# A change to a kernel

A Trainium2 kernel in raw Bass. Each change is traced through the code before it is run; then its result is given, and at the end why.

## The inputs

From the reference program:

~~~python
kernel_name = 'mk_cond_resid_d4_seqx_r8_2f5918'
~~~

The reference program's inputs, by name, type and shape:

~~~text
x: float32 [32, 32, 256]
itok_Bx257_0_4111: int32 [32, 257]
itok_B_37_3939: int32 [32]
itok_B_1_198: int32 [32]
itok_B_0_7: int32 [32]
fside_8xS_0: float32 [8, 32]
L0_cond_Wq: float32 [256, 256]
L0_cond_Wk: float32 [128, 256]
L0_cond_Wv: float32 [128, 256]
L0_cond_Wo: float32 [256, 256]
L0_cond_q_norm_scale: float32 [32]
L0_cond_k_norm_scale: float32 [32]
L0_cond_k_blocks: float32 [4112, 4, 16, 32]
L0_cond_v_blocks: float32 [4112, 4, 16, 32]
L1_cond_weights: float32 [200, 32, 32]
L2_cond_weights: float32 [8, 32, 32]
L3_cond_Wg: float32 [256, 1024]
L3_cond_Wu: float32 [256, 1024]
L3_cond_Wd: float32 [1024, 256]
L3_cond_Ag: float32 [8, 256, 16]
L3_cond_Bg: float32 [8, 16, 1024]
L3_cond_Au: float32 [8, 256, 16]
L3_cond_Bu: float32 [8, 16, 1024]
L3_cond_Ad: float32 [8, 1024, 16]
L3_cond_Bd: float32 [8, 16, 256]
~~~

## The kernel

This version passes the check below. Parts that the changes do not touch are left out, as marked.

~~~python
from contextlib import ExitStack
import concourse.bass as bass
import numpy as np
from concourse import mybir
F32 = mybir.dt.float32
F16 = mybir.dt.float16
F32R = mybir.dt.float32r
I32 = mybir.dt.int32
ALU = mybir.AluOpType
ACT = mybir.ActivationFunctionType
AX = mybir.AxisListType
P = 128
B, T, D = 32, 32, 256
H, G, HD = 8, 4, 32
GS = H // G
HALF = HD // 2
BLOCK, WINDOW = 16, 128
NBLK = 257
CACHE_BLOCKS = 16 * NBLK
GB = P // T
NG = B // GB
NPAIR = NG // 2
KD = D // P
SPAN = WINDOW + T
SLOTS = 12
BT = 8
NT = B // BT
BP = BT * SLOTS
BACK = WINDOW // BLOCK
WS = 3
NW = B * WS
KV = 2 * G * HD
BELEMS = G * BLOCK * HD
OLD_ROWS = B * SLOTS * BLOCK
NEW_ROWS = B * T
TILE_ROWS = BP * BLOCK
FF = 1024
NF = FF // P
NR = 128
RANK = 16
SCALE = 256.0 ** -0.5
EPS = 1e-6
THETA = 10000.0
BIG = 2.0 ** 100
TWO_PI = 2.0 * np.pi
PI_PARTS = (6.28125, 0.0019350051879882812, 3.019915981956753e-07)
MAGIC = 1.5 * 2.0 ** 23
PAIR_TOK = 2 * P
JOB = 4 * G * HD
def layout(fields):
    at, where = 0, {}
    for name, n in fields:
        where[name] = (at, at + n)
        at += n
    return where, at
# ... lines 56 to 63 left out
    def put(arr, where, name, v):
        lo, hi = where[name]
        arr[:, lo:hi] = v
# ... lines 67 to 94 left out
    put(c, C32, "wrt_b", s == np.arange(NW)[None, :] // WS)
    put(c, C32, "of_len", np.concatenate([s // GB == np.arange(NG)[None, :], s // BT == np.arange(NT)[None, :],
                                          np.ones((B, 1)), np.eye(B)], axis=1))
    g = np.arange(GB * NG)[None, :]
    put(c, C32, "group", s == (g % NG) * GB + g // NG)
    return a, b, c
FFN_PIECES = (["lora"] + [f"{k}{f}" for f in range(NF) for k in ("gate", "up")]
              + ["down00", "down01", "down10", "down11", "down_lora", "tail"])
STAGES = ["kt", "scores", "pt", "pv", "wo", "mix1", "mix2", "xt"]
LOOP_ORDER = (
    ["lora", "gate0", "up0", "gate1", "up1", ("kt", 0), "gate2", ("scores", 0), "up2", "gate3", "up3", "gate4",
     ("pt", 0), "up4", "gate5", ("pv", 0), "up5", ("wo", 0), "gate6", ("mix1", 0), "up6", ("mix2", 0), "gate7",
     ("xt", 0), ("kt", 1), "up7", ("scores", 1), "down00", "down01", "down10", ("pt", 1), "down11",
     ("pv", 1), "down_lora", ("wo", 1), ("mix1", 1), "tail", ("mix2", 1), ("xt", 1)])
START_ORDER = (
    [("kt", 0), ("kt", 1), ("move", 2), ("load", 3), ("scores", 0), ("scores", 1), ("winner", 1), ("split", "a"),
     ("pt", 0), ("pt", 1), ("winner", 2), ("move", 3), ("split", "gu0"), ("winner", 3), ("rows", 1),
     ("pv", 0), ("pv", 1), ("split", "gu1"), ("wo", 0), ("wo", 1), ("split", "b"), ("mix1", 0), ("mix1", 1),
     ("mix2", 0), ("mix2", 1), ("xt", 0), ("xt", 1)])
FIRST_ORDER = (
    [("use", "a"), "lora", ("use", "b"), ("use", "gu0"), "gate0", "up0", "gate1", "up1", ("split", "ad"), ("place", 1),
     "gate2", "up2", ("split", "d"), ("split", "bd"), "gate3", "up3", ("use", "gu1"), "gate4", "up4", ("kt", 0),
     "gate5", ("scores", 0), "up5", "gate6", "up6", ("pt", 0), "gate7", ("pv", 0), "up7", ("wo", 0), ("use", "d"),
     "down00", ("mix1", 0), "down01", ("mix2", 0), "down10", ("xt", 0), ("kt", 1), "down11", ("scores", 1),
     ("use", "ad"), "down_lora", ("pt", 1), ("use", "bd"), "tail", ("pv", 1), ("wo", 1), ("mix1", 1), ("mix2", 1),
     ("xt", 1)])
SPLITS = {"a": "pool", "gu0": "dve", "gu1": "dve", "b": "pool", "ad": "pool", "d": "pool", "bd": "pool"}
JOBS = [("k", 0), ("k", 4), ("q", 0), ("q", 2), ("q", 4), ("q", 6)]
POOL_JOBS = 3
def build(nc, x, table, lens, cond, subj, side, Wq, Wk, Wv, Wo, qs, ks, kb, vb, w1, w2,
          Wg, Wu, Wd, Ag, Bg, Au, Bu, Ad, Bd, c128, c96, c32, out):
    ctx = ExitStack()
    with ctx:
        def sb(name, shape, dt=F32):
            return ctx.enter_context(nc.sbuf_tensor(name, shape, dt))
        def share(*layers):
            sizes, made = [], []
            for layer in layers:
                with ExitStack() as inner:
                    made.append([inner.enter_context(nc.sbuf_tensor(name, shape, dt)) for name, shape, dt in layer])
                sizes.append(sum(-(-int(np.prod(shape[1:])) * (2 if dt == F16 else 4) // 32) * 8
                                 for _, shape, dt in layer))
            sb(f"place_of_{layers[0][0][0]}", [P, max(sizes)])
            return made
        def sem(name):
            return ctx.enter_context(nc.semaphore(name))
        kv_rows = nc.dram_tensor("kv_rows", (OLD_ROWS + NEW_ROWS, KV), F32, kind="Internal").ap()
        row_table = nc.dram_tensor("row_table", (B, SLOTS * BLOCK), F32, kind="Internal").ap()
        mix_rows = nc.dram_tensor("mix_rows", (2, B, T * T), F32, kind="Internal").ap()
# ... lines 144 to 148 left out
        def c1(name):
            return k128[:, C128[name][0]:C128[name][1]]
        def c9(name):
            return k96[:, C96[name][0]:C96[name][1]]
        def c3(name):
            return k32[:, C32[name][0]:C32[name][1]]
# ... lines 155 to 181 left out
        WEIGHTS = {"a": (a_raw[:, :], a_high[:, :], a_low[:, :]), "b": (b_raw[:, :], b_high[:, :], b_low[:, :]),
# ... lines 183 to 202 left out
        adapt = sb("adapt", [NR, B])
# ... lines 204 to 235 left out
        winner = sb("winner", [BP, NT * BLOCK])
        won = sb("won", [BP, NT * BLOCK])
        rows = sb("rows", [BP, NT * BLOCK])
# ... lines 239 to 248 left out
        R = range(2)
# ... lines 250 to 252 left out
        k_t = [sb(f"k_t{r}", [P, GB, SPAN]) for r in R]
# ... lines 254 to 268 left out
        x3_t = sb("x3_t", [P, KD, 2, P])
        xf_high = sb("xf_high", [P, KD * PAIR_TOK], F32R)
        xf_low = sb("xf_low", [P, KD * PAIR_TOK], F32R)
# ... lines 272 to 281 left out
        bank = [ctx.enter_context(nc.psum_tensor(f"bank{n}", [P, 512], F32)) for n in range(8)]
# ... lines 283 to 345 left out
        kt_psum = sem("kt_psum")
        far_kt_ready = sem("far_kt_ready")
        near_kt_ready = sem("near_kt_ready")
# ... lines 349 to 369 left out
        x3t_ready = sem("x3t_ready")
        xfhigh_ready = sem("xfhigh_ready")
        xf_ready = sem("xf_ready")
# ... lines 373 to 383 left out
        lowdraw_ready = sem("lowdraw_ready")
        lowdhigh_ready = sem("lowdhigh_ready")
        lowd_ready = sem("lowd_ready")
        down_psum = sem("down_psum")
        y_ready = sem("y_ready")
        y_out = sem("y_out")
        def over(ap, axis, n):
            ap = ap.unsqueeze(axis)
            shape = list(ap.shape)
            shape[axis] = n
            return ap.broadcast_to(shape)
        LOW_BANKS, HIGH_BANKS = bank[0:4], bank[4:8]
        FFN_BANKS = bank[4:8]
        SCORE = slice(0, 2 * SPAN)
        block = ctx.enter_context(nc.Block())
        def blocks_of(table, t0, t1):
            v = table.rearrange("(t b) (j o) -> (b j) t o", t=NT, o=BLOCK)[:, t0:t1, :]
            return v.rearrange("p t o -> p (t o)") if t1 - t0 == 1 else v
        def blocks_of_rows(t0, t1):
            v = rows[:, t0 * BLOCK:t1 * BLOCK]
            return v if t1 - t0 == 1 else v.rearrange("p (t o) -> p t o", o=BLOCK)
        @block.sync
        def _(sp):
# ... lines 407 to 419 left out
            def new_rows(i):
                sp.wait_ge(vk_ready, 2 * i + 2)
                sp.wait_ge(job_done, i + 1)
                lo = TILE_ROWS + 4 * i * P
                sp.dma_start(kv_rows[lo:lo + 4 * P, :].rearrange("(g p) c -> p g c", p=P),
                             new_kv[:, 4 * i:4 * i + 4, :]).then_inc(new_out, 16)
            def block_rows(t):
                sp.wait_ge(k_moved, t + 1)
                sp.wait_ge(v_moved, t + 1)
                lo = t * TILE_ROWS + (NEW_ROWS if t else 0)
                sp.dma_start(kv_rows[lo:lo + TILE_ROWS, :].rearrange("(p o) c -> p (o c)", o=BLOCK),
                             kv_blk[:, :, :].rearrange("p o c -> p (o c)")).then_inc(blk_out, 16)
            def rows_out_to_table(t0, t1):
                sp.wait_ge(rows_ready, 1 if t0 == 0 else 2)
                sp.dma_start(blocks_of(row_table, t0, t1), blocks_of_rows(t0, t1)).then_inc(rows_out, 16)
            def rows_back(t1):
                sp.wait_ge(rows_out, 16 if t1 == 1 else 32)
                sp.dma_start(row_b[0:t1 * BT, :], row_table[0:t1 * BT, :]).then_inc(rows_in, 16)
            block_rows(0)
# ... lines 439 to 443 left out
            sp.wait_ge(kv_in[1], 16 * (GB + 1))
            for a, src in enumerate((Ag, Au)):
                for k in range(KD):
                    at = (a * KD + k) * NR
                    sp.dma_start(a_raw[:, at:at + NR].rearrange("p (n r) -> p n r", r=RANK),
                                 src[:, k * P:(k + 1) * P, :].rearrange("n p r -> p n r")).then_inc(w_in["a"], 16)
            sp.wait_ge(job_done, len(JOBS))
            sp.wait_ge(q_ready, NT)
            sp.wait_ge(qt_psum, NT)
            for a, src in enumerate((Bg, Bu)):
                sp.dma_start(b_raw[:, a * FF:(a + 1) * FF], src.rearrange("n r f -> (n r) f")).then_inc(w_in["b"], 16)
            block_rows(2)
            for a, src in enumerate((Wg, Wu)):
                sp.dma_start(gu_raw[:, a * KD:(a + 1) * KD, :], src.rearrange("(k p) f -> p k f", p=P)
                             ).then_inc(w_in["gu"], 16)
            block_rows(3)
            rows_out_to_table(1, NT)
            sp.dma_start(d_raw[:, :].rearrange("p (k d) -> p k d", k=NF), Wd.rearrange("(k p) f -> p k f", p=P)
                         ).then_inc(w_in["d"], 16)
            rows_back(NT)
            for k in range(NF):
                sp.dma_start(ad_raw[:, k * NR:(k + 1) * NR].rearrange("p (n r) -> p n r", r=RANK),
                             Ad[:, k * P:(k + 1) * P, :].rearrange("n p r -> p n r")).then_inc(w_in["ad"], 16)
            sp.dma_start(bd_raw[:, :], Bd.rearrange("n r f -> (n r) f")).then_inc(w_in["bd"], 16)
            def store(m):
                for r in R:
                    sp.wait_ge(y_ready, 2 * m + r + 1)
                    sp.dma_start(out[bass.ds(m * 2 * GB + GB * r, GB), :, :].rearrange("s t d -> (s t) d"),
                                 xs[:, bass.ds(2 * m + r, 1), :].rearrange("p a d -> p (a d)")).then_inc(y_out, 16)
# ... lines 473 to 475 left out
        SPLIT_AT = {name: n + 1 for n, name in enumerate(SPLITS)}
        LOADS = {"a": 2 * KD, "b": 2, "gu0": 2, "gu1": 2, "ad": NF, "d": 1, "bd": 1}
        def take_low(eng, name):
            eng.wait_ge(high_ready, SPLIT_AT[name])
            raw, high, low = WEIGHTS[name]
            eng.tensor_tensor(low, raw, high.bitcast(F32), ALU.subtract).then_inc(split_ready[name], 1)
        @block.gpsimd
        def _(pool):
# ... lines 484 to 491 left out
            def load_blocks(t):
                for dst, src, seen, done in ((k_raw, kb, k_moved, k_in), (v_raw, vb, v_moved, v_in)):
                    if t:
                        pool.wait_ge(seen, t)
                    pool.indirect_dma_start(dst[:, :], None, src.rearrange("n g o d -> n (g o d)"),
                                            bass.IndirectOffsetOnAxis(ap=blk_i[:, t:t + 1], axis=0)).then_inc(done, 16)
# ... lines 498 to 521 left out
            load_blocks(1)
            def prepare(n, r, pair):
                table_rows = kv_rows if pair is not None else kv_rows[0:TILE_ROWS + NEW_ROWS, :]
                if pair is not None:
                    pool.wait_ge(kv_in[r], pair * (GB + 1) * 16)
                pool.tensor_copy(idx[r][:, 0:GB], far_i[:, bass.ds(GB * n, GB)]).then_inc(idx_ready, 1)
                pool.tensor_copy(idx[r][:, GB:GB + 1], near_i[:, bass.ds(n, 1)]).then_inc(idx_ready, 1)
# ... lines 529 to 539 left out
            def spread_q(n, r):
                for h in range(GS):
                    src = q_t[:, bass.ds(n, 1), h, :].rearrange("p a (s t) -> p (a s) t", s=GB)
                    pool.tensor_tensor(q_bd[r][:, :, :, h, :], over(src, 2, 2),
                                       over(over(c1("pair"), 1, GB), 3, T), ALU.mult).then_inc(qbd_ready, 1)
            def spread_w(n, r):
                for w in range(2):
                    src = mix_w[:, w, bass.ds(n, 1), :].rearrange("p a d -> p (a d)")
                    pool.tensor_tensor(w_mix[r][:, w, :, :], over(src, 1, GB), over(c1("sample"), 2, T),
                                       ALU.mult).then_inc(wmix_ready, 1)
# ... lines 550 to 560 left out
            def keep(n, r):
                pool.wait_ge(x3_ready, n + 1)
                pool.tensor_copy(xs[:, bass.ds(n, 1), :].rearrange("p a d -> p (a d)"), x3[r][:, :]).then_inc(x3_kept, 1)
# ... lines 564 to 602 left out
        def _(act):
# ... lines 604 to 615 left out
            def square(j):
                kind, g = JOBS[j]
                ng, src = (4, k_in_f) if kind == "k" else (2, q_in_f)
                if j:
                    act.wait_ge(ssum_ready, j)
                if kind == "q":
                    act.wait_ge(q_ready, g // 2 + 1)
                act.activation(sq[:, :], src[:, g:g + ng, :].rearrange("p t c -> p (t c)"), ACT.Square
                               ).then_inc(sq_ready, 1)
            def root(j):
                act.wait_ge(meansq_ready, j + 1)
                act.activation(rms[:, :], meansq[:, :], ACT.Sqrt).then_inc(rms_ready, 1)
            def take_q(i):
                act.wait_ge(q_psum, i + 1)
                act.copy(q_in_f[:, 2 * i:2 * i + 2, :].rearrange("p t c -> p (t c)"), bank[(5, 6, 1, 2)[i]][:, :]
                         ).then_inc(q_ready, 1)
            def move_k(t):
                act.wait_ge(k_in, 16 * (t + 1))
                if t:
                    act.wait_ge(blk_out, 16 * t)
                act.copy(kv_blk[:, :, 0:G * HD].rearrange("p o (g d) -> p o g d", d=HD),
                         k_raw[:, :].rearrange("p (g o d) -> p o g d", g=G, d=HD)).then_inc(k_moved, 1)
            def take_qt(i):
                act.wait_ge(qt_psum, i + 1)
                act.copy(q_t[:, 2 * i:2 * i + 2, :, :].rearrange("p g h t -> p (g h t)"), bank[3 + i % 2][:, :]
                         ).then_inc(qt_ready, 1)
            def take_vk(i):
                act.wait_ge(vk_psum, i + 1)
                src = bank[1 + i][:, :].rearrange("p (t c) -> p t c", t=2)
                act.copy(new_kv[:, 2 * i:2 * i + 2, G * HD:KV], src[:, :, 0:G * HD])
                act.copy(k_in_f[:, 2 * i:2 * i + 2, :], src[:, :, G * HD:KV]).then_inc(vk_ready, 1)
            take_vk(0)
            take_vk(1)
# ... lines 649 to 684 left out
            def attention(stage, n, r, b, pair):
                first = isinstance(pair, int) and pair == 0
                if stage == "kt":
                    act.wait_ge(kt_psum, n + 1)
                    act.copy(k_t[r][:, :, 0:P], b[0][:, :].rearrange("p (s i) -> p s i", s=GB)).then_inc(far_kt_ready, 1)
                elif stage == "scores":
                    for half in range(2):
                        act.wait_ge(ntop_ready, 2 * n + half + 1)
                        for j in range(4 * half, 4 * half + 4):
                            v = prob[r][:, j // 2, j % 2, :]
                            last = act.activation(v, v, ACT.Exp, bias=ntop[r][:, j:j + 1], scale=SCALE,
                                                  accum_out=den[r][:, j:j + 1])
                        last.then_inc(exp_ready, 1)
                elif stage == "pt":
                    act.wait_ge(pfar_psum, 2 * n + 1)
                    act.copy(p_far[r][:, 0:2, :].rearrange("p s c -> p (s c)"), b[2][:, :]).then_inc(pfar0_ready, 1)
                elif stage == "pv":
                    act.wait_ge(o_psum, n + 1)
                    act.copy(o_t[r][:, :, :, :].rearrange("p h s t -> p s h t"),
                             b[1][:, 0:2 * P].rearrange("p (s h t) -> p s h t", s=GB, h=GS)).then_inc(o_ready, 1)
                elif stage == "xt":
                    act.wait_ge(x3t_psum, n + 1)
                    act.copy(x3_t[:, :, r, :], b[0][:, 0:2 * P].rearrange("p (k t) -> p k t", k=KD)
                             ).then_inc(x3t_ready, 1)
            def take_high(name):
                act.wait_ge(w_in[name[0:2] if name in ("gu0", "gu1") else name], 16 * LOADS[name])
                if name in ("gu0", "gu1"):
                    act.wait_ge(v_moved, NT)
                    act.wait_ge(k_moved, NT)
                if name in ("b", "d"):
                    act.wait_ge(blk_out, 16 * NT)
                act.copy(WEIGHTS[name][1], WEIGHTS[name][0]).then_inc(high_ready, 1)
            def h_high_part(m, f):
                act.wait_ge(hf_ready, NF * m + f + 1)
                act.copy(h_high[:, f, :], hf[f % 2][:, :]).then_inc(hhigh_ready, 1)
            def ffn(piece, m):
                if piece == "lora":
                    act.wait_ge(x3t_ready, 2 * m + 2)
                    act.copy(xf_high[:, :], x3_t[:, :, :, :].rearrange("p k r t -> p (k r t)")
                             ).then_inc(xfhigh_ready, 1)
                elif piece == "up0":
                    act.wait_ge(lowraw_ready, m + 1)
                    act.copy(low_high[:, :], low_raw[:, :]).then_inc(lowhigh_ready, 1)
                if piece.startswith("up"):
                    f = int(piece[2:])
                    act.wait_ge(gu_psum, NF * m + f + 1)
                    act.activation(th[f % 3][:, :], FFN_BANKS[f % 3][:, 0:PAIR_TOK], ACT.Tanh,
                                   scale=0.5).then_inc(tanh_ready, 1)
                    if f:
                        h_high_part(m, f - 1)
                elif piece == "down00":
                    h_high_part(m, NF - 1)
                elif piece == "down_lora":
                    act.wait_ge(lowdraw_ready, m + 1)
                    act.copy(lowd_high[:, :], lowd_raw[:, :]).then_inc(lowdhigh_ready, 1)
            def steps(order, m, pair):
                first_pair = order is START_ORDER
                for step in order:
                    if isinstance(step, str):
                        ffn(step, m)
                    elif step[0] == "split":
                        take_high(step[1])
                    elif step[0] == "move":
                        move_k(step[1])
                    elif step[0] in STAGES:
                        stage, r = step
                        attention(stage, 2 * m + 2 + r, r, HIGH_BANKS if first_pair and r else LOW_BANKS, pair)
# ... lines 752 to 758 left out
        def _(dve):
            count = [0]
            def then(ins):
                count[0] += 1
                ins.then_inc(vector_order, 1)
                dve.wait_ge(vector_order, count[0])
# ... lines 765 to 799 left out
            dve.wait_ge(w_psum, 2)
            dve.tensor_copy(w_vkq[:, :, KV:], bank[6][:, :].rearrange("p (k c) -> p k c", k=KD)).then_inc(w_ready, 1)
            def writers():
                then(dve.tensor_copy(wr_i[:, :], len_all[0:BP, NG + NT:NG + NT + 1]))
# ... lines 804 to 812 left out
            def writer_blocks():
                dve.wait_ge(blk_in, 16 * NT)
                then(dve.tensor_copy(blk_f[:, :], blk_i[:, :]))
                dve.tensor_tensor(wid_sel[:, :, :], over(c9("writer"), 1, NT), over(blk_f[:, :], 2, BT * WS),
                                  ALU.mult).then_inc(widsel_ready, 1)
            def take_w_o():
                dve.wait_ge(w_psum, 3)
                dve.tensor_copy(w_o[:, :, :].rearrange("p h d -> p (h d)"), bank[7][:, :]).then_inc(w_ready, 1)
            def small_tables():
                then(dve.tensor_scalar(thresh[:, :], len_all[:, 16:16 + B], -BIG, BIG * WINDOW, ALU.mult, ALU.add))
                then(dve.tensor_scalar(adapt[:, :], len_all[:, 48:48 + B], c1("adapter"), None, ALU.is_equal))
                for k in range(4):
                    then(dve.tensor_scalar(bits_i[:, k:k + 1], len_i[:, :], k, 1, ALU.logical_shift_right,
                                           ALU.bitwise_and))
                then(dve.tensor_copy(bits[:, :], bits_i[:, :]))
            def move_v(t):
                dve.wait_ge(v_in, 16 * (t + 1))
                if t:
                    dve.wait_ge(blk_out, 16 * t)
                dve.tensor_copy(kv_blk[:, :, G * HD:KV].rearrange("p o (g d) -> p o g d", d=HD),
                                v_raw[:, :].rearrange("p (g o d) -> p o g d", g=G, d=HD)).then_inc(v_moved, 1)
            def norm_rope(j):
                kind, g = JOBS[j]
                n, nh, ng, src = (0, G, 4, k_in_f) if kind == "k" else (1, H, 2, q_in_f)
                dve.wait_ge(sq_ready, j + 1)
                dve.tensor_reduce(ssum[:, :], sq[:, :].rearrange("p (a d) -> p a d", d=HD), AX.X, ALU.add
                                  ).then_inc(ssum_ready, 1)
                dve.wait_ge(ssum_ready, j + 1)
                dve.tensor_scalar(meansq[:, :], ssum[:, :], 1.0 / HD, EPS, ALU.mult, ALU.add).then_inc(meansq_ready, 1)
                if kind == "k":
                    dve.wait_ge(vk_ready, g // 2 + 2)
                else:
                    dve.wait_ge(q_ready, g // 2 + 1)
                x4 = src[:, g:g + ng, :].rearrange("p t (h d) -> p t h d", d=HD)
                s4 = sin_x[:, :].rearrange("p (t h d) -> p t h d", t=ng, d=HD)
                for a in range(2):
                    mine, other = slice(a * HALF, (a + 1) * HALF), slice((1 - a) * HALF, (2 - a) * HALF)
                    then(dve.tensor_tensor(s4[:, :, :, mine], x4[:, :, :, other],
                                           over(rope_s[:, n, g:g + ng, mine], 2, nh), ALU.mult))
                if j < POOL_JOBS:
                    dve.wait_ge(cos_ready, j + 1)
                else:
                    then(dve.tensor_tensor(cos_x[:, :].rearrange("p (t h d) -> p t h d", t=ng, d=HD), x4,
                                           over(rope_c[:, n, g:g + ng, :], 2, nh), ALU.mult))
                then(dve.tensor_tensor(sin_x[:, :], sin_x[:, :], cos_x[:, :], ALU.add))
                dve.wait_ge(rms_ready, j + 1)
                then(dve.reciprocal(rstd[:, :], rms[:, :]))
                r4 = rstd[:, :].rearrange("p (t h) -> p t h", t=ng)
                if kind == "k":
                    last = dve.tensor_tensor(new_kv[:, g:g + 4, 0:G * HD].rearrange("p t (h d) -> p t h d", d=HD),
                                             s4, over(r4, 3, HD), ALU.mult)
                else:
                    if g:
                        dve.wait_ge(qt_psum, g // 2)
                    for h in range(GS):
                        last = dve.tensor_tensor(q_rot[:, :, h, :].rearrange("p t (g d) -> p t g d", d=HD),
                                                 sin_x[:, :].rearrange("p (t g h d) -> p t g h d", t=2, h=GS, d=HD)
                                                 [:, :, :, h, :],
                                                 over(r4.rearrange("p t (g h) -> p t g h", h=GS)[:, :, :, h], 3, HD),
                                                 ALU.mult)
                last.then_inc(job_done, 1)
                dve.wait_ge(job_done, j + 1)
            def find_winners(t):
                then(dve.tensor_scalar(same[:, :], wid_all[:, :], blk_f[:, t:t + 1], None, ALU.is_equal))
                then(dve.tensor_tensor(cand[:, :, :], wr_all[:, :, :], over(same[:, :], 1, BLOCK), ALU.mult))
                then(dve.tensor_reduce(winner[:, t * BLOCK:(t + 1) * BLOCK], cand[:, :, :], AX.X, ALU.max))
            def number_rows(t0, t1):
                c = slice(t0 * BLOCK, t1 * BLOCK)
                own = c9("own")[:, c]
                then(dve.tensor_scalar(won[:, c], winner[:, c], 0.0, None, ALU.is_gt))
                then(dve.scalar_tensor_tensor(winner[:, c], winner[:, c], float(TILE_ROWS - 1), own, ALU.add,
                                              ALU.subtract))
                then(dve.tensor_tensor(winner[:, c], winner[:, c], won[:, c], ALU.mult))
                dve.tensor_tensor(rows[:, c], winner[:, c], own, ALU.add).then_inc(rows_ready, 1)
            def shift_rows(ns):
                width = SLOTS * BLOCK
                for k in (3, 2, 1, 0):
                    width -= 1 << k
                    then(dve.tensor_tensor(row_d[0:ns, 0:width], row_b[0:ns, 1 << k:width + (1 << k)],
                                           row_b[0:ns, 0:width], ALU.subtract))
                    last = dve.scalar_tensor_tensor(row_b[0:ns, 0:width], row_d[0:ns, 0:width], bits[0:ns, k:k + 1],
                                                    row_b[0:ns, 0:width], ALU.mult, ALU.add)
                    if k:
                        then(last)
                last.then_inc(shift_ready, 1)
# ... lines 898 to 926 left out
            dve.tensor_copy(far_i[:, 0:BT], bank[0][:, 0:BT]).then_inc(place_ready, 1)
            dve.tensor_copy(near_i[:, 0:2], bank[0][:, B:B + 2]).then_inc(place_ready, 1)
            dve.tensor_copy(bias[:, :], bank[0][:, B + NG:B + 2 * NG]).then_inc(place_ready, 1)
            norm_rope(3)
            norm_rope(4)
            move_v(1)
            norm_rope(5)
            def row(ap, n):
                return ap[:, bass.ds(n, 1), :].rearrange("p a d -> p (a d)")
            def attention(stage, n, r, b, pair):
                first = isinstance(pair, int) and pair == 0
                if stage == "kt":
                    for s in range(GB):
                        last = dve.scalar_tensor_tensor(mask[r][:, s, :], c1("posbig"),
                                                        thresh[:, bass.ds(GB * n + s, 1)], c1("hide"),
                                                        ALU.subtract, ALU.min)
                    last.then_inc(mask_ready, 1)
                    dve.wait_ge(kt_psum, n + 1)
                    dve.tensor_copy(k_t[r][:, :, P:SPAN], b[1][:, 0:P].rearrange("p (s i) -> p s i", s=GB)
                                    ).then_inc(near_kt_ready, 1)
                elif stage == "scores":
                    dve.wait_ge(mask_ready, n + 1)
                    for half in range(2):
                        dve.wait_ge(scores_psum, 2 * n + half + 1)
                        dve.nop(nofuse=True)
                        for j in range(4 * half, 4 * half + 4):
                            s = (j // 2) % 2
                            last = dve.tensor_tensor_reduce(
                                prob[r][:, j // 2, j % 2, :], b[(2, 0)[half] + j % 2][:, s * SPAN:(s + 1) * SPAN],
                                mask[r][:, j // 2, :], 1.0, -3.0e38, ALU.add, ALU.max, top[r][:, j:j + 1])
                        last.then_inc(top_ready, 1)
                        dve.wait_ge(top_ready, 2 * n + half + 1)
                        q = slice(4 * half, 4 * half + 4)
                        dve.tensor_scalar(ntop[r][:, q], top[r][:, q], -SCALE, None, ALU.mult).then_inc(ntop_ready, 1)
                    for half in range(2):
                        dve.wait_ge(exp_ready, 2 * n + half + 1)
                        q = slice(4 * half, 4 * half + 4)
                        dve.reciprocal(rden[r][:, q], den[r][:, q]).then_inc(rden_ready, 1)
                elif stage == "pt":
                    dve.wait_ge(pfar_psum, 2 * n + 2)
                    dve.tensor_copy(p_far[r][:, 2:4, :].rearrange("p s c -> p (s c)"), b[3][:, :]
                                    ).then_inc(pfar1_ready, 1)
                    dve.wait_ge(pnear_psum, n + 1)
                    dve.tensor_tensor(p_near[r][:, :, :], over(b[0][:, 0:2 * P], 1, GB),
                                      over(c1("sample"), 2, 2 * P), ALU.mult).then_inc(pnear_ready, 1)
                elif stage == "wo":
                    dve.wait_ge(wo_psum, n + 1)
                    dve.tensor_tensor(x1[r][:, :], b[0][:, 0:D], row(xs, n), ALU.add).then_inc(x1_ready, 1)
                elif stage == "mix1":
                    dve.wait_ge(mix1_psum, n + 1)
                    dve.tensor_tensor(x2[r][:, :], b[2][:, 0:D], x1[r][:, :], ALU.add).then_inc(x2_ready, 1)
                elif stage == "mix2":
                    dve.wait_ge(mix2_psum, n + 1)
                    dve.wait_ge(x2_ready, n + 1)
                    if not first:
                        dve.wait_ge(x3_kept, n - 1)
                    dve.scalar_tensor_tensor(x3[r][:, :], b[3][:, 0:D], bias[:, bass.ds(n, 1)], x2[r][:, :],
                                             ALU.add, ALU.add).then_inc(x3_ready, 1)
            def h_low_part(m, f):
                dve.wait_ge(hhigh_ready, NF * m + f + 1)
                dve.tensor_tensor(h_low[:, f, :], hf[f % 2][:, :], h_high[:, f, :].bitcast(F32), ALU.subtract
                                  ).then_inc(h_ready, 1)
            def h_whole(m, f):
                b = FFN_BANKS[f % 3]
                at = NF * m + f + 1
                dve.wait_ge(tanh_ready, at)
                dve.scalar_tensor_tensor(gs[f % 2][:, :], th[f % 3][:, :], 1.0, b[:, 0:PAIR_TOK], ALU.add,
                                         ALU.mult).then_inc(gs_ready, 1)
                dve.wait_ge(gs_ready, at)
                dve.scalar_tensor_tensor(hf[f % 2][:, :], b[:, PAIR_TOK:], 0.5, gs[f % 2][:, :], ALU.mult,
                                         ALU.mult).then_inc(hf_ready, 1)
            def ffn(piece, m):
                if piece == "lora":
                    dve.wait_ge(xfhigh_ready, m + 1)
                    dve.tensor_tensor(xf_low[:, :], x3_t[:, :, :, :].rearrange("p k r t -> p (k r t)"),
                                      xf_high[:, :].bitcast(F32), ALU.subtract).then_inc(xf_ready, 1)
                    dve.wait_ge(low_psum, m + 1)
                    for a in range(2):
                        last = dve.tensor_tensor(
                            low_raw[:, a * PAIR_TOK:(a + 1) * PAIR_TOK].rearrange("p (s t) -> p s t", t=T),
                            FFN_BANKS[3][:, a * PAIR_TOK:(a + 1) * PAIR_TOK].rearrange("p (s t) -> p s t", t=T),
                            over(adapt[:, bass.ds(2 * GB * m, 2 * GB)], 2, T), ALU.mult)
                    last.then_inc(lowraw_ready, 1)
                if piece == "up0":
                    dve.wait_ge(lowhigh_ready, m + 1)
                    dve.tensor_tensor(low_low[:, :], low_raw[:, :], low_high[:, :].bitcast(F32), ALU.subtract
                                      ).then_inc(low_ready, 1)
                if piece.startswith("up"):
                    f = int(piece[2:])
                    h_whole(m, f)
                    if f:
                        h_low_part(m, f - 1)
                elif piece == "down00":
                    h_low_part(m, NF - 1)
                elif piece == "down_lora":
                    dve.wait_ge(lowd_psum, m + 1)
                    dve.tensor_tensor(lowd_raw[:, :].rearrange("p (s t) -> p s t", t=T),
                                      FFN_BANKS[0][:, 0:PAIR_TOK].rearrange("p (s t) -> p s t", t=T),
                                      over(adapt[:, bass.ds(2 * GB * m, 2 * GB)], 2, T), ALU.mult
                                      ).then_inc(lowdraw_ready, 1)
                    dve.wait_ge(lowdhigh_ready, m + 1)
                    dve.tensor_tensor(lowd_low[:, :], lowd_raw[:, :], lowd_high[:, :].bitcast(F32), ALU.subtract
                                      ).then_inc(lowd_ready, 1)
                elif piece == "tail":
                    for r in R:
                        dve.wait_ge(down_psum, 2 * m + r + 1)
                        dve.wait_ge(x3_kept, 2 * m + r + 1)
                        dve.tensor_tensor(row(xs, 2 * m + r), FFN_BANKS[3 - r][:, 0:D], row(xs, 2 * m + r), ALU.add
                                          ).then_inc(y_ready, 1)
            def steps(order, m, pair):
                first_pair = order is START_ORDER
                for step in order:
# ... lines 1039 to 1042 left out
                    elif step[0] == "rows":
                        number_rows(1, NT)
                    elif step[0] == "split" and SPLITS[step[1]] == "dve":
                        take_low(dve, step[1])
                    elif step[0] == "move":
                        move_v(step[1])
                    elif step[0] == "place":
                        dve.wait_ge(rows_in, 32)
                        shift_rows(B)
                        dve.wait_ge(place_psum, 2)
                        dve.tensor_copy(far_i[:, BT:B], bank[0][:, BT:B]).then_inc(place_ready, 1)
                        dve.tensor_copy(near_i[:, 2:NG], bank[0][:, B + 2:B + NG]).then_inc(place_ready, 1)
                    elif step[0] in STAGES:
                        stage, r = step
                        attention(stage, 2 * m + 2 + r, r, HIGH_BANKS if first_pair and r else LOW_BANKS, pair)
            steps(START_ORDER, -1, 0)
# ... lines 1059 to 1064 left out
        def _(pe):
# ... lines 1066 to 1088 left out
            def turn_w_o():
                pe.wait_ge(wo_in, 64)
                for h in range(GS):
                    for a in range(2):
                        last = pe.transpose(bank[7][:, h * D + a * P:h * D + (a + 1) * P], wo_raw[:, a, h, :], ident)
                last.then_inc(w_psum, 1)
            def project(i, dst, cols, done):
                for t in range(2):
                    for k in range(KD):
                        last = pe.matmul(bank[dst][:, t * D:(t + 1) * D], x_t[:, k, 2 * i + t, :], w_vkq[:, k, cols],
                                         start=(k == 0), stop=(k == KD - 1))
                last.then_inc(done, 1)
# ... lines 1101 to 1122 left out
            def turn_q(i):
                pe.wait_ge(job_done, 3 + i)
                if i >= 2:
                    pe.wait_ge(qt_ready, i - 1)
                for t in range(2):
                    for h in range(GS):
                        last = pe.transpose(bank[3 + i % 2][:, (t * GS + h) * P:(t * GS + h + 1) * P],
                                            q_rot[:, t, h, :], ident)
                last.then_inc(qt_psum, 1)
            def place(ns, with_bias):
                n = ns // GB
                pe.transpose(bank[0][:, 0:ns], row_b[0:ns, 0:P], ident[0:ns, 0:ns])
# ... lines 1135 to 1152 left out
            def attention(stage, n, r, b, pair):
                first = isinstance(pair, int) and pair == 0
                if stage == "kt":
                    pe.wait_ge(kv_in[r], (pair + 1) * (GB + 1) * 16)
                    if first:
                        pe.wait_ge(qt_ready, NT)
                    else:
                        pe.wait_ge(x3t_ready, n)
                    for s in range(GB):
                        pe.transpose(b[0][:, s * P:(s + 1) * P], far[r][:, s, 0:G * HD], ident)
                    pe.transpose(b[1][:, 0:P], near[r][:, 0:G * HD], ident).then_inc(kt_psum, 1)
                elif stage == "scores":
                    pe.wait_ge(far_kt_ready, n + 1)
                    pe.wait_ge(near_kt_ready, n + 1)
                    pe.wait_ge(qbd_ready, 2 * n + 2)
                    for half in range(2):
# ... lines 1169 to 1210 left out
                elif stage == "mix2":
                    pe.wait_ge(x2_ready, n + 1)
                    pe.matmul(b[3][:, 0:D], w_mix[r][:, 1, :, :].rearrange("p s d -> p (s d)"), x2[r][:, :],
                              start=True, stop=True).then_inc(mix2_psum, 1)
                elif stage == "xt":
                    pe.wait_ge(x3_ready, n + 1)
                    if not first:
                        pe.wait_ge(xf_ready, pair)
                    for k in range(KD):
                        last = pe.transpose(b[0][:, k * P:(k + 1) * P], x3[r][:, k * P:(k + 1) * P], ident)
                    last.then_inc(x3t_psum, 1)
            def product(dst, w, x, start, stop):
                for n, (a, b) in enumerate(((0, 0), (0, 1), (1, 0))):
                    last = pe.matmul(dst, w[a], x[b], start=start and n == 0, stop=stop and n == 2)
                return last
            def base_product(a, f):
                for k in range(KD):
                    product(FFN_BANKS[f % 3][:, a * PAIR_TOK:(a + 1) * PAIR_TOK],
                            [w[:, a, k, f * P:(f + 1) * P] for w in w_gu], [x[:, k, :] for x in m_xf], k == 0, False)
            def ffn(piece, m):
                if piece == "lora":
                    pe.wait_ge(xf_ready, m + 1)
                    for a in range(2):
                        for k in range(KD):
                            last = product(FFN_BANKS[3][:, a * PAIR_TOK:(a + 1) * PAIR_TOK],
                                           [w[:, a, k, :] for w in w_a], [x[:, k, :] for x in m_xf],
                                           k == 0, k == KD - 1)
                    last.then_inc(low_psum, 1)
                elif piece.startswith("gate") or piece.startswith("up"):
                    a = int(piece.startswith("up"))
                    f = int(piece[-1])
                    if piece == "gate0":
                        for n in range(3):
                            base_product(0, n)
                        pe.wait_ge(low_ready, m + 1)
                    elif a == 0 and f >= 3:
                        pe.wait_ge(hf_ready, NF * m + f - 2)
                        base_product(0, f)
                    elif a:
                        base_product(1, f)
                    last = product(FFN_BANKS[f % 3][:, a * PAIR_TOK:(a + 1) * PAIR_TOK],
                                   [w[:, a, f * P:(f + 1) * P] for w in w_b], [x[:, a, :] for x in m_low], False, True)
                    if a:
                        last.then_inc(gu_psum, 1)
                elif piece == "down_lora":
                    pe.wait_ge(h_ready, NF * m + NF)
                    for k in range(NF):
                        last = product(FFN_BANKS[0][:, 0:PAIR_TOK], [w[:, k, :] for w in w_ad],
                                       [x[:, k, :] for x in m_h], k == 0, k == NF - 1)
                    last.then_inc(lowd_psum, 1)
                elif piece == "tail":
                    for r in R:
                        for k in range(NF - 2, NF):
                            down(r, k)
                    pe.wait_ge(lowd_ready, m + 1)
                    for r in R:
                        product(FFN_BANKS[3 - r][:, 0:D], [x[:, r * P:(r + 1) * P] for x in m_lowd],
                                w_bd, False, True).then_inc(down_psum, 1)
                else:
                    r, third = int(piece[4]), int(piece[5])
                    if r == 0:
                        pe.wait_ge(h_ready, NF * m + 3 * third + 3)
                    for k in range(3 * third, 3 * third + 3):
                        down(r, k)
            def down(r, k):
                product(FFN_BANKS[3 - r][:, 0:D], [x[:, k, r * P:(r + 1) * P] for x in m_h],
                        [w[:, k, :] for w in w_d], k == 0, False)
            def steps(order, m, pair):
                first_pair = order is START_ORDER
                for step in order:
# ... lines 1281 to 1284 left out
                    elif step[0] == "place":
                        pe.wait_ge(shift_ready, 2)
                        pe.wait_ge(x3t_ready, 2)
                        place(B, False)
                        pe.wait_ge(place_ready, 5)
# ... lines 1290 to 1298 left out
NAMES = [("x", "x"), ("itok_Bx257_0_4111", "table"), ("itok_B_37_3939", "lens"), ("itok_B_1_198", "cond"),
# ... lines 1300 to 1304 left out
def kernel(**inputs):
# ... lines 1306 to 1309 left out
    def give(name, a):
        a = np.ascontiguousarray(a)
        arrays[f"in_{name}"] = a
        args[name] = nc.dram_tensor(f"in_{name}", a.shape, mybir.dt.from_np(a.dtype), kind="ExternalInput").ap()
# ... lines 1314 to 1317 left out
    args["out"] = nc.dram_tensor("out", (B, T, D), F32, kind="ExternalOutput").ap()
# ... lines 1319 to 1322 left out
~~~

## The check

Each version is built for the chip and then run in the instruction-level simulator with its race detector on. The run must end, and the outputs must be finite and agree with the reference within bounds. A version can fail by a data race, a semaphore race, a deadlock, NaN or inf, wrong values, a read of memory that it has not written, or a refusal by the build. The simulator fills memory that was never written with NaN and refuses most reads of bytes that still belong to an earlier tile.

## Change 1, to the kernel above

~~~diff
--- before.py
+++ after.py
@@ -98,27 +98,27 @@
     g = np.arange(GB * NG)[None, :]
     put(c, C32, "group", s == (g % NG) * GB + g // NG)
     return a, b, c
-FFN_PIECES = (["lora"] + [f"{k}{f}" for f in range(NF) for k in ("gate", "up")]
+FFN_PIECES = (["lora", "adapt"] + [f"{k}{f}" for f in range(NF) for k in ("gate", "up")]
               + ["down00", "down01", "down10", "down11", "down_lora", "tail"])
-STAGES = ["kt", "scores", "pt", "pv", "wo", "mix1", "mix2", "xt"]
+STAGES = ["kt", "scores", "pt", "pv", "wo", "mix1", "mix2", "xt", "xf"]
 LOOP_ORDER = (
-    ["lora", "gate0", "up0", "gate1", "up1", ("kt", 0), "gate2", ("scores", 0), "up2", "gate3", "up3", "gate4",
-     ("pt", 0), "up4", "gate5", ("pv", 0), "up5", ("wo", 0), "gate6", ("mix1", 0), "up6", ("mix2", 0), "gate7",
-     ("xt", 0), ("kt", 1), "up7", ("scores", 1), "down00", "down01", "down10", ("pt", 1), "down11",
-     ("pv", 1), "down_lora", ("wo", 1), ("mix1", 1), "tail", ("mix2", 1), ("xt", 1)])
+    ["lora", "adapt", "gate0", "up0", "gate1", "up1", ("kt", 0), "gate2", "up2", ("scores", 0), "gate3", "up3",
+     "gate4", "up4", ("pt", 0), "gate5", "up5", ("pv", 0), "gate6", ("wo", 0), "up6", ("kt", 1), ("mix1", 0),
+     "gate7", ("mix2", 0), "up7", ("xt", 0), ("scores", 1), "down00", ("xf", 0), "down01", "down10", "down11",
+     ("pt", 1), "down_lora", ("pv", 1), ("wo", 1), ("mix1", 1), ("mix2", 1), ("xt", 1), ("xf", 1), "tail"])
 START_ORDER = (
-    [("kt", 0), ("kt", 1), ("move", 2), ("load", 3), ("scores", 0), ("scores", 1), ("winner", 1), ("split", "a"),
-     ("pt", 0), ("pt", 1), ("winner", 2), ("move", 3), ("split", "gu0"), ("winner", 3), ("rows", 1),
-     ("pv", 0), ("pv", 1), ("split", "gu1"), ("wo", 0), ("wo", 1), ("split", "b"), ("mix1", 0), ("mix1", 1),
-     ("mix2", 0), ("mix2", 1), ("xt", 0), ("xt", 1)])
+    [("kt", 0), ("kt", 1), ("move", 2), ("load", 3), ("scores", 0), ("scores", 1), ("split", "a"),
+     ("pt", 0), ("pt", 1), ("move", 3), ("winner", 2), ("winner", 3), ("rows", 1), ("pv", 0), ("pv", 1), ("wo", 0),
+     ("wo", 1), ("split", "gu0"), ("mix1", 0), ("mix1", 1), ("split", "gu1"), ("mix2", 0), ("mix2", 1), ("split", "b"),
+     ("xt", 0), ("xt", 1), ("xf", 0), ("xf", 1)])
 FIRST_ORDER = (
-    [("use", "a"), "lora", ("use", "b"), ("use", "gu0"), "gate0", "up0", "gate1", "up1", ("split", "ad"), ("place", 1),
-     "gate2", "up2", ("split", "d"), ("split", "bd"), "gate3", "up3", ("use", "gu1"), "gate4", "up4", ("kt", 0),
-     "gate5", ("scores", 0), "up5", "gate6", "up6", ("pt", 0), "gate7", ("pv", 0), "up7", ("wo", 0), ("use", "d"),
-     "down00", ("mix1", 0), "down01", ("mix2", 0), "down10", ("xt", 0), ("kt", 1), "down11", ("scores", 1),
-     ("use", "ad"), "down_lora", ("pt", 1), ("use", "bd"), "tail", ("pv", 1), ("wo", 1), ("mix1", 1), ("mix2", 1),
-     ("xt", 1)])
-SPLITS = {"a": "pool", "gu0": "dve", "gu1": "dve", "b": "pool", "ad": "pool", "d": "pool", "bd": "pool"}
+    [("use", "a"), "lora", ("shift", 1), "adapt", ("place", 1), ("use", "b"), ("use", "gu0"), "gate0", "up0", "gate1",
+     "up1", "gate2", "up2", ("split", "ad"), "gate3", "up3", ("kt", 0), ("use", "gu1"), "gate4", ("scores", 0), "up4",
+     "gate5", ("split", "d"), "up5", ("pt", 0), "gate6", "up6", ("pv", 0), ("kt", 1), ("split", "bd"), ("wo", 0),
+     "gate7", ("mix1", 0), "up7", ("mix2", 0), ("scores", 1), ("use", "d"), "down00", ("xt", 0), ("xf", 0), "down01",
+     "down10", "down11", ("pt", 1), ("use", "ad"), "down_lora", ("pv", 1), ("wo", 1), ("mix1", 1), ("mix2", 1),
+     ("xt", 1), ("xf", 1), ("use", "bd"), "tail"])
+SPLITS = {"a": "pool", "gu0": "dve", "gu1": "pool", "b": "dve", "ad": "pool", "d": "dve", "bd": "pool"}
 JOBS = [("k", 0), ("k", 4), ("q", 0), ("q", 2), ("q", 4), ("q", 6)]
 POOL_JOBS = 3
 def build(nc, x, table, lens, cond, subj, side, Wq, Wk, Wv, Wo, qs, ks, kb, vb, w1, w2,
@@ -387,6 +387,8 @@
         down_psum = sem("down_psum")
         y_ready = sem("y_ready")
         y_out = sem("y_out")
+        def xf_half(t, r):
+            return t[:, :].rearrange("p (k t) -> p k t", k=KD)[:, :, r * P:(r + 1) * P]
         def over(ap, axis, n):
             ap = ap.unsqueeze(axis)
             shape = list(ap.shape)
@@ -447,12 +449,12 @@
                     at = (a * KD + k) * NR
                     sp.dma_start(a_raw[:, at:at + NR].rearrange("p (n r) -> p n r", r=RANK),
                                  src[:, k * P:(k + 1) * P, :].rearrange("n p r -> p n r")).then_inc(w_in["a"], 16)
+            block_rows(2)
             sp.wait_ge(job_done, len(JOBS))
             sp.wait_ge(q_ready, NT)
             sp.wait_ge(qt_psum, NT)
             for a, src in enumerate((Bg, Bu)):
                 sp.dma_start(b_raw[:, a * FF:(a + 1) * FF], src.rearrange("n r f -> (n r) f")).then_inc(w_in["b"], 16)
-            block_rows(2)
             for a, src in enumerate((Wg, Wu)):
                 sp.dma_start(gu_raw[:, a * KD:(a + 1) * KD, :], src.rearrange("(k p) f -> p k f", p=P)
                              ).then_inc(w_in["gu"], 16)
@@ -704,8 +706,13 @@
                              b[1][:, 0:2 * P].rearrange("p (s h t) -> p s h t", s=GB, h=GS)).then_inc(o_ready, 1)
                 elif stage == "xt":
                     act.wait_ge(x3t_psum, n + 1)
+                    if not first:
+                        act.wait_ge(xf_ready, n - 1)
                     act.copy(x3_t[:, :, r, :], b[0][:, 0:2 * P].rearrange("p (k t) -> p k t", k=KD)
                              ).then_inc(x3t_ready, 1)
+                elif stage == "xf":
+                    act.wait_ge(x3t_ready, n + 1)
+                    act.copy(xf_half(xf_high, r), x3_t[:, :, r, :]).then_inc(xfhigh_ready, 1)
             def take_high(name):
                 act.wait_ge(w_in[name[0:2] if name in ("gu0", "gu1") else name], 16 * LOADS[name])
                 if name in ("gu0", "gu1"):
@@ -718,11 +725,7 @@
                 act.wait_ge(hf_ready, NF * m + f + 1)
                 act.copy(h_high[:, f, :], hf[f % 2][:, :]).then_inc(hhigh_ready, 1)
             def ffn(piece, m):
-                if piece == "lora":
-                    act.wait_ge(x3t_ready, 2 * m + 2)
-                    act.copy(xf_high[:, :], x3_t[:, :, :, :].rearrange("p k r t -> p (k r t)")
-                             ).then_inc(xfhigh_ready, 1)
-                elif piece == "up0":
+                if piece == "up0":
                     act.wait_ge(lowraw_ready, m + 1)
                     act.copy(low_high[:, :], low_raw[:, :]).then_inc(lowhigh_ready, 1)
                 if piece.startswith("up"):
@@ -930,20 +933,21 @@
             norm_rope(3)
             norm_rope(4)
             move_v(1)
+            find_winners(1)
             norm_rope(5)
             def row(ap, n):
                 return ap[:, bass.ds(n, 1), :].rearrange("p a d -> p (a d)")
             def attention(stage, n, r, b, pair):
                 first = isinstance(pair, int) and pair == 0
                 if stage == "kt":
+                    dve.wait_ge(kt_psum, n + 1)
+                    dve.tensor_copy(k_t[r][:, :, P:SPAN], b[1][:, 0:P].rearrange("p (s i) -> p s i", s=GB)
+                                    ).then_inc(near_kt_ready, 1)
                     for s in range(GB):
                         last = dve.scalar_tensor_tensor(mask[r][:, s, :], c1("posbig"),
                                                         thresh[:, bass.ds(GB * n + s, 1)], c1("hide"),
                                                         ALU.subtract, ALU.min)
                     last.then_inc(mask_ready, 1)
-                    dve.wait_ge(kt_psum, n + 1)
-                    dve.tensor_copy(k_t[r][:, :, P:SPAN], b[1][:, 0:P].rearrange("p (s i) -> p s i", s=GB)
-                                    ).then_inc(near_kt_ready, 1)
                 elif stage == "scores":
                     dve.wait_ge(mask_ready, n + 1)
                     for half in range(2):
@@ -982,6 +986,10 @@
                         dve.wait_ge(x3_kept, n - 1)
                     dve.scalar_tensor_tensor(x3[r][:, :], b[3][:, 0:D], bias[:, bass.ds(n, 1)], x2[r][:, :],
                                              ALU.add, ALU.add).then_inc(x3_ready, 1)
+                elif stage == "xf":
+                    dve.wait_ge(xfhigh_ready, n + 1)
+                    dve.tensor_tensor(xf_half(xf_low, r), x3_t[:, :, r, :], xf_half(xf_high, r).bitcast(F32),
+                                      ALU.subtract).then_inc(xf_ready, 1)
             def h_low_part(m, f):
                 dve.wait_ge(hhigh_ready, NF * m + f + 1)
                 dve.tensor_tensor(h_low[:, f, :], hf[f % 2][:, :], h_high[:, f, :].bitcast(F32), ALU.subtract
@@ -996,10 +1004,7 @@
                 dve.scalar_tensor_tensor(hf[f % 2][:, :], b[:, PAIR_TOK:], 0.5, gs[f % 2][:, :], ALU.mult,
                                          ALU.mult).then_inc(hf_ready, 1)
             def ffn(piece, m):
-                if piece == "lora":
-                    dve.wait_ge(xfhigh_ready, m + 1)
-                    dve.tensor_tensor(xf_low[:, :], x3_t[:, :, :, :].rearrange("p k r t -> p (k r t)"),
-                                      xf_high[:, :].bitcast(F32), ALU.subtract).then_inc(xf_ready, 1)
+                if piece == "adapt":
                     dve.wait_ge(low_psum, m + 1)
                     for a in range(2):
                         last = dve.tensor_tensor(
@@ -1046,9 +1051,10 @@
                         take_low(dve, step[1])
                     elif step[0] == "move":
                         move_v(step[1])
-                    elif step[0] == "place":
+                    elif step[0] == "shift":
                         dve.wait_ge(rows_in, 32)
                         shift_rows(B)
+                    elif step[0] == "place":
                         dve.wait_ge(place_psum, 2)
                         dve.tensor_copy(far_i[:, BT:B], bank[0][:, BT:B]).then_inc(place_ready, 1)
                         dve.tensor_copy(near_i[:, 2:NG], bank[0][:, B + 2:B + NG]).then_inc(place_ready, 1)
@@ -1214,8 +1220,6 @@
                               start=True, stop=True).then_inc(mix2_psum, 1)
                 elif stage == "xt":
                     pe.wait_ge(x3_ready, n + 1)
-                    if not first:
-                        pe.wait_ge(xf_ready, pair)
                     for k in range(KD):
                         last = pe.transpose(b[0][:, k * P:(k + 1) * P], x3[r][:, k * P:(k + 1) * P], ident)
                     last.then_inc(x3t_psum, 1)
@@ -1229,7 +1233,9 @@
                             [w[:, a, k, f * P:(f + 1) * P] for w in w_gu], [x[:, k, :] for x in m_xf], k == 0, False)
             def ffn(piece, m):
                 if piece == "lora":
-                    pe.wait_ge(xf_ready, m + 1)
+                    pe.wait_ge(xf_ready, 2 * m + 2)
+                    if not (isinstance(m, int) and m == 0):
+                        pe.wait_ge(y_ready, 2 * m - 1)
                     for a in range(2):
                         for k in range(KD):
                             last = product(FFN_BANKS[3][:, a * PAIR_TOK:(a + 1) * PAIR_TOK],
@@ -1241,6 +1247,8 @@
                     f = int(piece[-1])
                     if piece == "gate0":
                         for n in range(3):
+                            if n == 2 and not (isinstance(m, int) and m == 0):
+                                pe.wait_ge(y_ready, 2 * m)
                             base_product(0, n)
                         pe.wait_ge(low_ready, m + 1)
                     elif a == 0 and f >= 3:
@@ -1266,7 +1274,7 @@
                     for r in R:
                         product(FFN_BANKS[3 - r][:, 0:D], [x[:, r * P:(r + 1) * P] for x in m_lowd],
                                 w_bd, False, True).then_inc(down_psum, 1)
-                else:
+                elif piece.startswith("down"):
                     r, third = int(piece[4]), int(piece[5])
                     if r == 0:
                         pe.wait_ge(h_ready, NF * m + 3 * third + 3)
~~~

### Trace

1. Hunks, in diff order.
- Order lists: "adapt" joins `FFN_PIECES`, "xf" joins `STAGES`. `LOOP_ORDER`, `START_ORDER` and `FIRST_ORDER` are rewritten; `SPLITS` changes owners of gu1, b and d.
- `xf_half`: a new view of columns r*128..r*128+127 of each k in `xf_high`/`xf_low`.
- sync: `block_rows(2)` moves ahead of the `job_done`, `q_ready` and `qt_psum` waits.
- act: "xt" gains `act.wait_ge(xf_ready, n - 1)`. "xf" copies half r to `xf_high` and increments `xfhigh_ready`. The "lora" copy goes.
- dve: `find_winners(1)` moves before `norm_rope(5)`. In "kt" the near copy comes before the masks. "xf" makes `xf_low`. The low_raw product is now "adapt". "shift" splits off "place".
- pe: "xt" loses `pe.wait_ge(xf_ready, pair)`. "lora" waits `xf_ready` 2m+2 and `y_ready` 2m-1. "gate0" waits `y_ready` 2m at n == 2. The final `else` becomes `elif piece.startswith("down")`.

2. Split numbering: does `SPLIT_AT` still match act's order? Dict order is a, gu0, gu1, b, ad, d, bd = 1..7. Act meets a, gu0, gu1, b in START and ad, d, bd in FIRST. The counts match. Pool's steps for gu1 are left out.

3. sync: could the earlier `block_rows(2)` block something that the moves need? It waits `k_moved` 3 and `v_moved` 3. `move_k(2)` and `move_v(2)` come in START after both "kt" stages, and need `k_in`/`v_in` 48 and `blk_out` 32 from `block_rows(1)`. START's "kt" needs `qt_ready` NT, produced by the jobs, which need nothing from sync behind `block_rows(2)` in the printed lines. The "a" weights are issued ahead of it, so `take_high("a")` is served. `take_high("gu0")` waits for "gu" and `k_moved` 4; move 3 precedes it in START and needs `blk_out` 48, which `block_rows(2)` gives. No cycle appears there.

4. `xf_ready`/`xfhigh_ready` units: formerly one per pair, now one per n. START has m = -1, so n = 0, 1 and both counts reach 2. `pe.wait_ge(xf_ready, 2 * m + 2)` at m = 0 asks 2, at m = 1 asks 4. Act's "xt" for n = 2 asks `xf_ready` 1, which is the dve read of `x3_t` half 0 for n = 0. That covers dve's read, and act's own read too, since dve waited on `xfhigh_ready`.

5. Is `xf_high` overwritten while PE still reads it for pair m? ("xf", 0) follows "down00" on act in both lists. There act ran `h_high_part(m, NF - 1)`, which waits `hf_ready` NF*m+8. That comes from dve after `tanh_ready`, which comes from act after `gu_psum` NF*m+8, incremented by up7's last matmul. The Trainium skill's TensorE page says matmuls start and complete in program order, so every gate and up read is finished. The write is ordered, and `xf_low` follows through `xfhigh_ready`.

6. FFN banks with "tail" late. "lora" of pair m writes `FFN_BANKS[3]`, read by the r = 0 tail as `y_ready` number 2m-1; the wait is exactly that. gate0 with n = 2 writes `FFN_BANKS[2]`, read by r = 1, number 2m; matched. At m = 0 both are skipped, and START's r = 1 use of `HIGH_BANKS` ends with `x3t_ready` 2, which precedes `xf_ready` 2.

7. "adapt" on pe: the old `else` would have parsed `int(piece[4])` on "adapt", giving `int("t")`. The new `elif` avoids that. On dve "adapt" waits `low_psum` m+1; "up0" then waits `lowhigh_ready`, and act waits `lowraw_ready`. PE's `low_ready` wait sits in gate0, after lora. This chain is acyclic.

8. "shift" on dve before "adapt": waits `rows_in` 32 from `rows_back(NT)`, which needs `rows_ready` 2 from ("rows", 1) in START. PE "place" needs `shift_ready` 2 and `x3t_ready` 2, both reachable, then `place_ready` 5 from dve's "place". Dve reaches that after "adapt", which needs only PE's earlier lora. It closes.

9. The new orders against PE's "kt" waits. The order lists now place ("kt", 1) ahead of ("xt", 0). FIRST: `("pv", 0), ("kt", 1), ("split", "bd"), ("wo", 0), "gate7", ("mix1", 0), "up7", ("mix2", 0), ("scores", 1), ("use", "d"), "down00", ("xt", 0)`. LOOP: `("wo", 0), "up6", ("kt", 1), ("mix1", 0), "gate7", ("mix2", 0), "up7", ("xt", 0)`. Before the change, ("xt", 0) preceded ("kt", 1) in both. PE's "kt" reads:
`if first: pe.wait_ge(qt_ready, NT)`
`else: pe.wait_ge(x3t_ready, n)`.
No hunk touches these lines.

10. Question: can PE satisfy that wait at r = 1? Counts of `x3t_ready`: its incrementer is act's "xt" copy, once per n. START gives n = 0 and n = 1, so 2. In FIRST m = 0, ("kt", 0) has n = 2 and asks 2: met. ("kt", 1) has n = 3 and asks 3. The third increment is act's "xt" with n = 2, which waits `x3t_psum` 3. The third `x3t_psum` increment comes from PE's "xt" with r = 0: `last.then_inc(x3t_psum, 1)`, after twelve or so later list entries on PE. PE's stream stands at the wait in ("kt", 1) and never reaches it.

11. Could PE take n differently, or reorder? Part of PE's steps is left out, as is the call that sets m and pair. Act and dve use `2 * m + 2 + r` with their shared `kt_psum` n+1 waits, so PE's n must agree with theirs. Under the old lists the same wait asked for exactly the ("xt", 0) just before it, which fits n = 3. "first" is false in FIRST if pair is 1 there, as the `(pair + 1) * (GB + 1) * 16` gather count and n = 2, 3 being pair 1 imply. The queue's reorder window pulls weight loads ahead of matmuls, but does not move a sequencer wait.

12. Could another engine break the cycle? Act at ("kt", 1) waits `kt_psum` 4, and dve likewise after its reordered near copy; both also stop. Act's ("xt", 0) is behind that anyway. Nothing else printed increments `x3t_ready`.

13. Remaining places. `find_winners(1)` earlier: each write passes through `then`, and `blk_f` is written by `writer_blocks`, whose call is left out; `find_winners(t)` uses separate `winner` columns. Dve "kt" swap: the near copy waits `kt_psum` as before, and masks precede the `mask_ready` wait in "scores". `xf_half` operands are 128 partitions in SBUF, [128, 2, 128] on each side; shapes agree.

14. Weighing. START and the early part of FIRST run through. The first certain fault is PE's ("kt", 1) for n = 3, waiting for `x3t_ready` 3, which depends on PE's own later ("xt", 0). This holds on every schedule. No earlier race was found in the printed lines. The forecast is a hang.

Verdict before the run: it deadlocks (chance of passing: 3 in 100).

### Result

The version deadlocked.

~~~text
DeadlockException: Deadlock detected!
simulate(): machine quiescent with 70 timeline(s) still parked — deadlock:
  core 0 I-1400: parked on SemWait { wait: SyncWait { sync_type: semaphore, id: 175, ant_name: Some("kt_psum"), wait_mode: sem_ge_imm, wait_value: Some(4), wait_reg: None }, receive_overhead_ns: 7 }
  core 0 I-2302: parked on SemWait { wait: SyncWait { sync_type: semaphore, id: 199, ant_name: Some("x3t_ready"), wait_mode: sem_ge_imm, wait_value: Some(3), wait_reg: None }, receive_overhead_ns: 29 }
[cut]
~~~

## Trying a fix

Step 10 found it: I-2302 is PE's `x3t_ready` 3 wait in ("kt", 1), n = 3; I-1400, `kt_psum` 4, waits behind it. The list is cut. Both orders need `("xt", 0)` before `("kt", 1)`; FIRST's `("scores", 1)` also reuses `bank[0]` too early. Reordering preserves bank protection.

~~~diff
--- before.py
+++ after.py
@@ -104,6 +104,6 @@
 LOOP_ORDER = (
     ["lora", "adapt", "gate0", "up0", "gate1", "up1", ("kt", 0), "gate2", "up2", ("scores", 0), "gate3", "up3",
-     "gate4", "up4", ("pt", 0), "gate5", "up5", ("pv", 0), "gate6", ("wo", 0), "up6", ("kt", 1), ("mix1", 0),
-     "gate7", ("mix2", 0), "up7", ("xt", 0), ("scores", 1), "down00", ("xf", 0), "down01", "down10", "down11",
+     "gate4", "up4", ("pt", 0), "gate5", "up5", ("pv", 0), "gate6", ("wo", 0), "up6", ("mix1", 0),
+     "gate7", ("mix2", 0), "up7", ("xt", 0), ("kt", 1), ("scores", 1), "down00", ("xf", 0), "down01", "down10", "down11",
      ("pt", 1), "down_lora", ("pv", 1), ("wo", 1), ("mix1", 1), ("mix2", 1), ("xt", 1), ("xf", 1), "tail"])
 START_ORDER = (
@@ -115,6 +115,6 @@
     [("use", "a"), "lora", ("shift", 1), "adapt", ("place", 1), ("use", "b"), ("use", "gu0"), "gate0", "up0", "gate1",
      "up1", "gate2", "up2", ("split", "ad"), "gate3", "up3", ("kt", 0), ("use", "gu1"), "gate4", ("scores", 0), "up4",
-     "gate5", ("split", "d"), "up5", ("pt", 0), "gate6", "up6", ("pv", 0), ("kt", 1), ("split", "bd"), ("wo", 0),
-     "gate7", ("mix1", 0), "up7", ("mix2", 0), ("scores", 1), ("use", "d"), "down00", ("xt", 0), ("xf", 0), "down01",
+     "gate5", ("split", "d"), "up5", ("pt", 0), "gate6", "up6", ("pv", 0), ("split", "bd"), ("wo", 0),
+     "gate7", ("mix1", 0), "up7", ("mix2", 0), ("xt", 0), ("kt", 1), ("scores", 1), ("use", "d"), "down00", ("xf", 0), "down01",
      "down10", "down11", ("pt", 1), ("use", "ad"), "down_lora", ("pv", 1), ("wo", 1), ("mix1", 1), ("mix2", 1),
      ("xt", 1), ("xf", 1), ("use", "bd"), "tail"])
~~~

PE now issues the transpose behind `x3t_ready` 3 before waiting for it, and act reaches its copy before its own ("kt", 1). Attention stages regain their former relative order in both lists, so the former bank waits apply. ("xf", 0) stays after "down00", keeping its `xf_high` protection. No count changes. The main risk is a fault in the left-out Pool steps or in storage shared with the moved weight splits, hidden until now. Chance of passing: 77 in 100.

The patched version passed the check.

The run confirms that the patched orders finish with correct values; it tests neither list's edit alone, and the patched version was not run on a chip. The patch cures the cycle but gives up the early ("kt", 1). The try's "reuses `bank[0]` too early" is imprecise: `("scores", 1), ("use", "d"), "down00", ("xt", 0)` let the later transposes overwrite unread scores. Whether a left-out wait prevented that is not shown.

## Why change 1 failed

The deciding rule is that an engine executes its waits in program order, so none may need an increment that only its own later instruction can bring about. Before the change, ("xt", 0) stood directly before ("kt", 1) in both lists, and the same wait kept the new transposes behind act's read. A chip would hang as well: the Trainium skill's hang guide lists unsatisfiable semaphore waits as a cause.

The trace in hindsight. The forecast was right, by the true cause. Step 10 decided it, after step 9 noticed the reversed pair and quoted the wait no hunk touches. One slip: step 10 says "after twelve or so later list entries on PE", but in `FIRST_ORDER` ("xt", 0) is the tenth entry after ("kt", 1). Another is in step 12, which has dve stop "after its reordered near copy": the line `dve.wait_ge(kt_psum, n + 1)` stands before that copy, so dve stops ahead of it.

The parked values fit step 11's reading of n and `first`, which leaned on left-out parts of `steps` and the call giving m and pair. Step 3's `block_rows(1)` and step 13's call of `writer_blocks` also rest on left-out lines. The patched version's pass fits the steps that found the other moves sound, but proves none of them alone.

To carry over. When an order list is rearranged, check every stage's waits, whether that stage moved or not, with real counts, against the increments that the same engine can trigger only through entries now standing later in its list.
